# Folding the value bias into the evacuation of the transposed attention output, and the output bias straight into the residual stream

A Trainium2 kernel in raw Bass, reviewed for correctness before it was run.

## The reference

~~~python
import numpy as np
import jax
import jax.numpy as jnp
def _softmax(x, axis=-1):
    return jax.nn.softmax(x, axis=axis)
def _gelu(x):
    return jax.nn.gelu(x, approximate=True)
def _silu(x):
    return jax.nn.silu(x)
def _sigmoid(x):
    return jax.nn.sigmoid(x)
def _layernorm(x, axis=-1, eps=1e-05):
    m = jnp.mean(x, axis=axis, keepdims=True)
    v = jnp.var(x, axis=axis, keepdims=True)
    return (x - m) / jnp.sqrt(v + eps)
def _scatter_add(tgt, idx, src, axis=0):
    return tgt.at[idx].add(src)
def _segment_sum(src, seg, n):
    return jax.ops.segment_sum(src, seg, n)
kernel_name = 'mk_vit_tower_d1_tok_img768_r4_afa6cb'
def setup_inputs(seed: int=0):
    np.random.seed(seed)
    _w = jnp.asarray
    def _rec_inputs():
        import jax
        import jax.numpy as jnp
        _rk = jax.random.key(seed)
        x = -0.000348323 + 0.999952 * jax.random.normal(jax.random.fold_in(_rk, 1), (8, 3, 128, 128), jnp.float32)
        return x
    x = _rec_inputs()
    def _L0_tok_setup():
        import jax, jax.numpy as jnp
        import numpy as np
        PATCH = 16
        DIM = 192
        LN_EPS = 1e-05
        def _spt_forward(x, ln_gamma, ln_beta, w, b):
            B, C, H, W = x.shape
            p = PATCH
            x_right = jnp.pad(x, ((0, 0), (0, 0), (0, 0), (1, 0)))[:, :, :, :-1]
            x_left = jnp.pad(x, ((0, 0), (0, 0), (0, 0), (0, 1)))[:, :, :, 1:]
            x_down = jnp.pad(x, ((0, 0), (0, 0), (1, 0), (0, 0)))[:, :, :-1, :]
            x_up = jnp.pad(x, ((0, 0), (0, 0), (0, 1), (0, 0)))[:, :, 1:, :]
            xc = jnp.concatenate((x, x_right, x_left, x_down, x_up), axis=1)
            C5 = 5 * C
            h, wgrid = (H // p, W // p)
            tokens = xc.reshape(B, C5, h, p, wgrid, p)
            tokens = tokens.transpose(0, 2, 4, 3, 5, 1)
            tokens = tokens.reshape(B, h * wgrid, p * p * C5)
            mean = jnp.mean(tokens, axis=-1, keepdims=True)
            var = jnp.var(tokens, axis=-1, keepdims=True)
            normed = (tokens - mean) * jax.lax.rsqrt(var + LN_EPS) * ln_gamma + ln_beta
            return jnp.einsum('bnd,de->bne', normed, w) + b
        key = jax.random.key(seed)
        k1, k2 = jax.random.split(key)
        B, C, H, W = (32, 3, 96, 96)
        patch_dim = PATCH * PATCH * 5 * C
        x = jax.random.normal(k1, (B, C, H, W), dtype=jnp.float32)
        ln_gamma = jnp.ones((patch_dim,), dtype=jnp.float32)
        ln_beta = jnp.zeros((patch_dim,), dtype=jnp.float32)
        w = jax.random.normal(k2, (patch_dim, DIM), dtype=jnp.float32) * patch_dim ** (-0.5)
        b = jnp.zeros((DIM,), dtype=jnp.float32)
        return {'x': x, 'ln_gamma': ln_gamma, 'ln_beta': ln_beta, 'w': w, 'b': b}
    _L0_tok_all = _L0_tok_setup()
    _L0_tok_in = {k: v for k, v in _L0_tok_all.items() if k in ('ln_gamma', 'ln_beta', 'w', 'b')}
    del _L0_tok_all
    def _L0_attn_setup():
        import jax, jax.numpy as jnp
        import numpy as np
        B, S, D = (2, 512, 192)
        H, STRIDE = (12, 8)
        HD = D // H
        def _stride_mask(S, stride, causal):
            i = jnp.arange(S)[:, None]
            j = jnp.arange(S)[None, :]
            strided = j % stride == 0
            if causal:
                strided = strided & (j <= i)
            return strided | (j == i) | (j == i - 1)
        key = jax.random.key(seed)
        k0, k1, k2 = jax.random.split(key, 3)
        x = jax.random.normal(k0, (B, S, D), dtype=jnp.float32)
        qkv_w = jax.random.normal(k1, (3 * D, D), dtype=jnp.float32) * 0.02
        qkv_b = jnp.zeros((3 * D,), dtype=jnp.float32)
        out_w = jax.random.normal(k2, (D, D), dtype=jnp.float32) * 0.02
        out_b = jnp.zeros((D,), dtype=jnp.float32)
        return {'x': x, 'qkv_w': qkv_w, 'qkv_b': qkv_b, 'out_w': out_w, 'out_b': out_b}
    _L0_attn_all = _L0_attn_setup()
    _L0_attn_in = {k: v for k, v in _L0_attn_all.items() if k in ('qkv_w', 'qkv_b', 'out_w', 'out_b')}
    del _L0_attn_all
    def _L0_ffn_setup():
        import jax, jax.numpy as jnp
        import numpy as np
        E, C, F, K = (8, 192, 768, 2)
        key = jax.random.key(seed)
        k0, k1, k2, k3 = jax.random.split(key, 4)
        B, T = (8, 512)
        return {'x': jax.random.normal(k0, (B, T, C), jnp.float32), 'router_w': jax.random.normal(k1, (E, C), jnp.float32) * 0.02, 'w1': jax.random.normal(k2, (E, C, F), jnp.float32) * 0.02, 'b1': jnp.zeros((E, F), jnp.float32), 'w2': jax.random.normal(k3, (E, F, C), jnp.float32) * 0.02, 'b2': jnp.zeros((E, C), jnp.float32)}
    _L0_ffn_all = _L0_ffn_setup()
    _L0_ffn_in = {k: v for k, v in _L0_ffn_all.items() if k in ('router_w', 'w1', 'b1', 'w2', 'b2')}
    del _L0_ffn_all
    return {'x': x, 'L0_tok_ln_gamma': _L0_tok_in['ln_gamma'], 'L0_tok_ln_beta': _L0_tok_in['ln_beta'], 'L0_tok_w': _L0_tok_in['w'], 'L0_tok_b': _L0_tok_in['b'], 'L0_attn_qkv_w': _L0_attn_in['qkv_w'], 'L0_attn_qkv_b': _L0_attn_in['qkv_b'], 'L0_attn_out_w': _L0_attn_in['out_w'], 'L0_attn_out_b': _L0_attn_in['out_b'], 'L0_ffn_router_w': _L0_ffn_in['router_w'], 'L0_ffn_w1': _L0_ffn_in['w1'], 'L0_ffn_b1': _L0_ffn_in['b1'], 'L0_ffn_w2': _L0_ffn_in['w2'], 'L0_ffn_b2': _L0_ffn_in['b2']}
def reference(x, L0_tok_ln_gamma, L0_tok_ln_beta, L0_tok_w, L0_tok_b, L0_attn_qkv_w, L0_attn_qkv_b, L0_attn_out_w, L0_attn_out_b, L0_ffn_router_w, L0_ffn_w1, L0_ffn_b1, L0_ffn_w2, L0_ffn_b2):
    import jax
    import jax.numpy as jnp
    def _L0_tok_ref(x, ln_gamma, ln_beta, w, b):
        import jax, jax.numpy as jnp
        import numpy as np
        PATCH = 16
        DIM = 192
        LN_EPS = 1e-05
        def _spt_forward(x, ln_gamma, ln_beta, w, b):
            B, C, H, W = x.shape
            p = PATCH
            x_right = jnp.pad(x, ((0, 0), (0, 0), (0, 0), (1, 0)))[:, :, :, :-1]
            x_left = jnp.pad(x, ((0, 0), (0, 0), (0, 0), (0, 1)))[:, :, :, 1:]
            x_down = jnp.pad(x, ((0, 0), (0, 0), (1, 0), (0, 0)))[:, :, :-1, :]
            x_up = jnp.pad(x, ((0, 0), (0, 0), (0, 1), (0, 0)))[:, :, 1:, :]
            xc = jnp.concatenate((x, x_right, x_left, x_down, x_up), axis=1)
            C5 = 5 * C
            h, wgrid = (H // p, W // p)
            tokens = xc.reshape(B, C5, h, p, wgrid, p)
            tokens = tokens.transpose(0, 2, 4, 3, 5, 1)
            tokens = tokens.reshape(B, h * wgrid, p * p * C5)
            mean = jnp.mean(tokens, axis=-1, keepdims=True)
            var = jnp.var(tokens, axis=-1, keepdims=True)
            normed = (tokens - mean) * jax.lax.rsqrt(var + LN_EPS) * ln_gamma + ln_beta
            return jnp.einsum('bnd,de->bne', normed, w) + b
        return _spt_forward(x, ln_gamma, ln_beta, w, b)
    def _L0_attn_ref(x, qkv_w, qkv_b, out_w, out_b):
        import jax, jax.numpy as jnp
        import numpy as np
        B, S, D = (2, 512, 192)
        H, STRIDE = (12, 8)
        HD = D // H
        def _stride_mask(S, stride, causal):
            i = jnp.arange(S)[:, None]
            j = jnp.arange(S)[None, :]
            strided = j % stride == 0
            if causal:
                strided = strided & (j <= i)
            return strided | (j == i) | (j == i - 1)
        Bx, Sx, Dx = x.shape
        qkv = x @ qkv_w.T + qkv_b
        qkv = qkv.reshape(Bx, Sx, 3, H, HD)
        q, k, v = jnp.transpose(qkv, (2, 0, 3, 1, 4))
        scale = HD ** (-0.5)
        attn = jnp.einsum('bhid,bhjd->bhij', q, k) * scale
        mask = _stride_mask(Sx, STRIDE, True)
        attn = jnp.where(mask[None, None], attn, -jnp.inf)
        a = jax.nn.softmax(attn, axis=-1)
        a = jnp.nan_to_num(a, nan=0.0)
        out = jnp.einsum('bhij,bhjd->bhid', a, v)
        out = jnp.transpose(out, (0, 2, 1, 3)).reshape(Bx, Sx, Dx)
        return out @ out_w.T + out_b
    def _L0_ffn_ref(x, router_w, w1, b1, w2, b2):
        import jax, jax.numpy as jnp
        import numpy as np
        E, C, F, K = (8, 192, 768, 2)
        B, T, Cc = x.shape
        flat = x.reshape(-1, Cc)
        logits = flat @ router_w.T
        probs = jax.nn.softmax(logits.astype(jnp.float32), axis=-1)
        top_w, top_i = jax.lax.top_k(probs, K)
        top_w = (top_w / top_w.sum(-1, keepdims=True)).astype(x.dtype)
        out = jnp.zeros_like(flat)
        for e in range(E):
            w_e = jnp.sum(top_w * (top_i == e), axis=-1)[:, None]
            h = jax.nn.gelu(flat @ w1[e] + b1[e], approximate=False)
            out = out + w_e * (h @ w2[e] + b2[e])
        return out.reshape(B, T, Cc)
    h = _L0_tok_ref(x, L0_tok_ln_gamma, L0_tok_ln_beta, L0_tok_w, L0_tok_b)
    h = h + _L0_attn_ref(_layernorm(h, axis=-1), L0_attn_qkv_w, L0_attn_qkv_b, L0_attn_out_w, L0_attn_out_b)
    h = h + _L0_ffn_ref(_layernorm(h, axis=-1), L0_ffn_router_w, L0_ffn_w1, L0_ffn_b1, L0_ffn_w2, L0_ffn_b2)
    return h
_drawn_inputs = setup_inputs
def setup_inputs(seed=0):
    import zlib
    import numpy as np
    out = dict(_drawn_inputs(seed))
    spreads = {'L0_tok_ln_gamma': (1.0, 0.2),
     'L0_tok_ln_beta': (0.0, 0.1),
     'L0_tok_b': (0.0, 0.1),
     'L0_attn_qkv_b': (0.0, 0.288),
     'L0_attn_out_b': (0.0, 0.1),
     'L0_ffn_b1': (0.0, 0.39),
     'L0_ffn_b2': (0.0, 0.1)}
    factors = {}
    for name, (base, spread) in spreads.items():
        noise = np.random.default_rng([zlib.crc32(name.encode()), seed]).standard_normal(out[name].shape)
        drawn = base * np.exp(spread * noise) if base else spread * noise
        out[name] = jnp.asarray(drawn.astype(out[name].dtype))
    for name, factor in factors.items():
        out[name] = (out[name] * factor).astype(out[name].dtype)
    return out
~~~

## The kernel before

This version passed the check below.

Parts that the change does not touch are left out, as marked.

~~~python
from contextlib import ExitStack
import concourse.bass as bass
from concourse import mybir
F32 = mybir.dt.float32
F32R = mybir.dt.float32r
U32 = mybir.dt.uint32
ALU = mybir.AluOpType
ACT = mybir.ActivationFunctionType
AX_X = mybir.AxisListType.X
P = 128
PATCH = 16
LN_EPS = 1e-5
HEADS = 12
STRIDE = 8
NEG = -1e30
def vit_tower(nc, x, tok_gamma, tok_beta, tok_w, tok_b, qkv_w, qkv_b, out_w, out_b,
              router_w, w1, b1, w2, b2, out):
    B, C, IMG, _ = x.shape
    D = tok_w.shape[1]
    E, _, F = w1.shape
    GRID = IMG // PATCH
    S = GRID * GRID
    T = B * S
    TT = T // P
    HD = D // HEADS
    NK = S // STRIDE
    SHIFTS = 5
    FEAT = SHIFTS * C * PATCH * PATCH
    QR = PATCH // 2
    REM = D - P
    FC = F // P
    SPAN = 3 * D + D + E
    OUT0, ROUT0 = 3 * D, 4 * D
    WROWS = 96
    HALO = 112
    NX = 8
    LMH = 2 * D + 2
    HIGH0 = D + 2
    STAGE = 2 * F + FC * D
    assert (D, HD, S, T, E, F) == (192, 16, 64, 512, 8, 768)
    with ExitStack() as ctx:
        def sb(name, shape, dt=F32):
            return ctx.enter_context(nc.sbuf_tensor(name, shape, dt))
        def sem(name):
            return ctx.enter_context(nc.semaphore(name))
        ps = ctx.enter_context(nc.psum_tensor("ps", [P, 8, 512], F32))
# ... lines 47 to 89 left out
        W1H, W1L, W1R, W2S = 0, F, 2 * F, 3 * F
        wsplit = [sb(f"wsplit{i}", [P, 3 * F + FC * 2 * D], F32R) for i in range(2)]
        wlmh = wsplit[1][:, 0:NX * LMH].rearrange("p (k n) -> p k n", k=NX)
        stage0 = sb("stage0", [P, STAGE])
        staged = [stage0[:, :], early[:, 0:STAGE]]
        mcol = sb("mcol", [P, 2, 2])
        u_bias = sb("u_bias", [P, 2, D])
        u_sum, bias_row = u_bias[:, 0], u_bias[:, 1]
        tokb_row = sb("tokb_row", [1, D])
        qkvb_row = sb("qkvb_row", [P, 3 * D])
        outb_row = sb("outb_row", [P, D])
        st4 = sb("st4", [P, 6, TT])
        h_raw = sb("h", [P, TT * D])
        h = h_raw[:, :].rearrange("p (t d) -> p t d", t=TT)
        pick = h_raw[:, 0:2 * HALO].rearrange("p (k n) -> p k n", k=2)
        t_a = sb("t_a", [P, TT, D])
        beta_part = t_a[:, 0]
        raw = sb("raw", [P, 9 * 2 * P])
        wraw = raw[0:WROWS, :].rearrange("p (n d) -> p n d", n=9)
        wat = sb("wat", [P, 3, SPAN], F32R)
        b1raw = sb("b1raw", [E * FC, P])
        b1t = sb("b1t", [P, E * FC])
        bqk = sb("bqk", [P, 4])
        bias_v = sb("bias_v", [P, 2])
        const_row = sb("const_row", [P, D])
        bn = sb("bn", [P, 2, TT, 6])
        mv = sb("mv", [P, 2, TT, 2])
        ve = sb("ve", [P, 2, TT])
        rs = sb("rs", [P, 2, TT])
        norm = sb("norm", [P, TT * 2 * P])
        n1 = n2 = norm[:, :].rearrange("p (t n) -> p t n", t=TT)
        tiles = [a.rearrange("p (w q x) -> p w q x", w=GRID, q=QR)
                 for a in (stage0[:, 0:TT * 2 * P], stage0[:, TT * 2 * P:2 * TT * 2 * P], norm[:, :])]
        nt = sb("nt", [P, 4, T], F32R)
        G, TG = 2, 2 * P
# ... lines 125 to 128 left out
        PROWS = HEADS * (NK + 2)
# ... lines 130 to 136 left out
        NS = NK + 2
# ... lines 138 to 149 left out
        NG = 4
# ... lines 151 to 180 left out
        s_t1, s_t2, s_h = (sem(n) for n in ("s_t1", "s_t2", "s_h"))
        s_bn, s_mv, s_ve, s_rs, s_n, s_ndup = (sem(n) for n in ("s_bn", "s_mv", "s_ve", "s_rs", "s_n", "s_ndup"))
        s_nt, s_nhi, s_nlo = (sem(n) for n in ("s_nt", "s_nhi", "s_nlo"))
        s_qt, s_qtsb, s_kt, s_kbd = (sem(n) for n in ("s_qt", "s_qtsb", "s_kt", "s_kbd"))
        s_vps, s_vbd, s_tok, s_vtok = (sem(n) for n in ("s_vps", "s_vbd", "s_tok", "s_vtok"))
        s_mask, s_maskx, s_prod, s_nearps, s_nearsb, s_sps, s_mx, s_sub, s_exp, s_rden = (
            sem(n) for n in ("s_mask", "s_maskx", "s_prod", "s_nearps", "s_nearsb", "s_sps", "s_mx", "s_sub", "s_exp", "s_rden"))
        s_ptps, s_pt, s_pv, s_nvp, s_nv, s_pvn, s_ao, s_aodup = (
            sem(n) for n in ("s_ptps", "s_pt", "s_pv", "s_nvp", "s_nv", "s_pvn", "s_ao", "s_aodup"))
        s_vbias, s_row, s_hrow, s_at, s_ahi, s_alo, s_op, s_h2 = (
            sem(n) for n in ("s_vbias", "s_row", "s_hrow", "s_at", "s_ahi", "s_alo", "s_op", "s_h2"))
        s_n2t, s_n2hi, s_n2lo = (sem(n) for n in ("s_n2t", "s_n2hi", "s_n2lo"))
        s_rl, s_rlsb, s_rt, s_gsub, s_gexp, s_gtop, s_gidx, s_gate = (
            sem(n) for n in ("s_rl", "s_rlsb", "s_rt", "s_gsub", "s_gexp", "s_gtop", "s_gidx", "s_gate"))
        d_b2, s_b2add = (sem(n) for n in ("d_b2", "s_b2add"))
        s_mm1, s_gelu, s_ghi, s_glo, s_mm2 = (sem(n) for n in ("s_mm1", "s_gelu", "s_ghi", "s_glo", "s_mm2"))
        s_w1hi, s_w2hi, s_w1m, s_w1lo, s_w2lo = (
            sem(n) for n in ("s_w1hi", "s_w2hi", "s_w1m", "s_w1lo", "s_w2lo"))
        s_evl, s_acc, s_dve = (sem(n) for n in ("s_evl", "s_acc", "s_dve"))
        block = ctx.enter_context(nc.Block())
        XB = [1, 2, 3, 4, 5, 6]
        HB = [1, 2, 7, 3]
        HB_OF = [0, 1, None, 2]
        WB = [5, 0, 6, 5]
        EMB0, SQB, UB, BETAB = 1, 6, 0, 7
        NTB, QB, KB, VB, VRB, NB, SB = (6, 5), (2, 4), (1, 3), (6, 5), (1, 6, 3, 5), (2, 4), (0, 7)
        PTB, PVB, ATB, OB, N2B = (2, 4), (0, 7), (1, 6), (2, 4), (3, 5)
        RB, VBB, RTB = 7, 3, 6
        EARLY = 3
        LAG = 3
        HPB = [0, 1, 2, 3]
        AB = [4, 5, 6, 7]
        MERGES = [(0, c, s) for s in range(SHIFTS) for c in (0, 1)]
        MERGES += [(0, 2, 0), (0, 2, 1), (0, 2, 2), (0, 2, 3), "halo 0", (0, 2, 4), "halo 1"]
        MERGES += [(1, c, s) for s in range(1, SHIFTS) for c in (0, 1)]
        MERGES += [(1, 2, s) for s in range(1, SHIFTS)]
        def merged(half, c, s=SHIFTS - 1):
            return MERGES.index((half, c, s)) + 1
        WGROUPS = [(0, 0, 4, 0), (1, 0, 4, 0), (0, 4, 4, 384), (1, 4, 4, 384)]
        XGROUPS = 2 * C
        OFF = [0, 1, -1, PATCH, -PATCH]
# ... lines 222 to 236 left out
        GATHERS = 3
# ... lines 238 to 242 left out
        def split_low_w1(pool, e, slot):
            st, ws = staged[slot], wsplit[slot]
            pool.wait_ge(s_w1hi, e * 2 + 1)
            nc.gpsimd.tensor_tensor(ws[:, W1L:W1L + F], st[:, 0:F], ws[:, W1H:W1H + F].bitcast(F32),
                                    ALU.subtract).then_inc(s_w1m, 1)
            pool.wait_ge(s_w1m, e + 1)
            pool.wait_ge(s_w1hi, e * 2 + 2)
            nc.gpsimd.tensor_tensor(ws[REM:P, W1R:W1R + F], st[REM:P, F:2 * F],
                                    ws[REM:P, W1R:W1R + F].bitcast(F32), ALU.subtract).then_inc(s_w1lo, 1)
            pool.wait_ge(s_w1lo, e + 1)
        def split_low_w2(pool, e, slot):
# ... lines 254 to 257 left out
            nc.gpsimd.tensor_tensor(w2v[:, :, 0:D], st[:, 2 * F:].rearrange("p (c n) -> p c n", c=FC),
                                    w2v[:, :, D:].bitcast(F32), ALU.subtract).then_inc(s_w2lo, 1)
        def copy(o, a):
            return nc.scalar.activation(o, a, ACT.Copy)
        def split_high(slot, part):
            st, ws = staged[slot], wsplit[slot]
            if part < 2:
                to = (W1H, W1R)[part]
                copy(ws[:, to:to + F], st[:, part * F:(part + 1) * F]).then_inc(s_w1hi, 1)
            else:
                c = slice((part - 2) * FC // 2, (part - 1) * FC // 2)
                copy(ws[:, W2S:].rearrange("p (c n) -> p c n", c=FC)[:, c, D:],
                     st[:, 2 * F:].rearrange("p (c n) -> p c n", c=FC)[:, c]).then_inc(s_w2hi, 1)
        def small_dmas(sp):
            def every(ap):
                return ap.unsqueeze(0).broadcast_to([P, ap.shape[0]])
            sp.dma_start(wraw[:, 0:6, 0:D], qkv_w.rearrange("(n p) d -> p n d", p=WROWS)).then_inc(d_small, 16)
            sp.dma_start(wraw[:, 6:8, 0:D], out_w.rearrange("(n p) d -> p n d", p=WROWS)).then_inc(d_small, 16)
            sp.dma_start(wraw[0:E, 8, 0:D], router_w).then_inc(d_small, 16)
            sp.dma_start(b1raw[:], b1.rearrange("e (c p) -> (e c) p", p=P)).then_inc(d_small, 16)
            sp.dma_start(qkvb_row[:], every(qkv_b)).then_inc(d_rows, 16)
            sp.dma_start(outb_row[:], every(out_b)).then_inc(d_rows, 16)
            for n, (o, m) in enumerate(((0, P), (P, REM), (D, P), (D + P, REM))):
                sp.dma_start(bqk[0:m, n:n + 1], qkv_b[o:o + m].unsqueeze(1),
                             allow_slow_non_contiguous=True).then_inc(d_bqk, 16)
            for rows, n, o in ((slice(0, P), 0, 2 * D), (slice(0, REM), 1, 2 * D + P), (slice(REM, P), 1, 2 * D + P)):
                sp.dma_start(bias_v[rows, n:n + 1], qkv_b[o:o + rows.stop - rows.start].unsqueeze(1),
                             allow_slow_non_contiguous=True).then_inc(d_bqk, 16)
        SMALL_DMAS, BQK_DMAS = 4, 7
        def triple(dst, x_of, w_of, x_stationary, first=True, last=True):
# ... lines 288 to 302 left out
        HALO_W_DMAS = 3 * C
# ... lines 304 to 312 left out
        STAGE_DMAS = 4
        @block.sync
        def _(sp):
# ... lines 316 to 330 left out
            for c in range(C):
# ... lines 332 to 335 left out
                sp.dma_start(w_halo[64 + PATCH * c:64 + PATCH * (c + 1)], above_below).then_inc(d_halo_w, 16)
            sp.dma_start(tokb_row[:], tok_b.unsqueeze(0)).then_inc(d_tokb, 16)
            small_dmas(sp)
            sp.wait_ge(s_xt, XGROUPS)
# ... lines 340 to 347 left out
            sp.wait_ge(s_sps, G)
            sp.dma_start(b2_rows, b2.rearrange("e d -> (e d)").unsqueeze(0).broadcast_to([P, E * D])).then_inc(d_b2, 16)
            with sp.Fori(1, E // 2) as i:
                for slot in range(2):
# ... lines 352 to 360 left out
        def _(pool):
# ... lines 362 to 444 left out
                                        neg_half[:, 0:2], ALU.pow).then_inc(s_rs, 1)
            pool.wait_ge(c_ones, 3)
            for g in range(G):
                ts = slice(2 * g, 2 * g + 2)
                pool.wait_ge(s_stat, g + 1)
                nc.gpsimd.tensor_tensor(st4[:, 5, ts], st4[:, 4, ts], neg_half[:, ts], ALU.pow).then_inc(s_pow, 1)
                if g == 0:
                    rstd(0, 0)
            rstd(0, 1)
            pool.wait_ge(s_nlo, G)
            split_low_w1(pool, 0, 0)
            split_low_w2(pool, 0, 0)
            pool.wait_ge(s_n, TT)
            pool.wait_ge(s_row, 1)
            nc.gpsimd.tensor_tensor(h[:, :, :], h[:, :, :], const_row[:, :].unsqueeze(1).broadcast_to([P, TT, D]),
                                    ALU.add).then_inc(s_hrow, 1)
            def near_values(g):
                ts = slice(2 * g, 2 * g + 2)
                pool.wait_ge(s_exp, g + 1)
                for s in range(2):
                    nc.gpsimd.tensor_tensor(part_sum[g][:, s].rearrange("p t (g d) -> p t g d", d=HD),
                                            vv[:, ts, s].rearrange("p t (g d) -> p t g d", d=HD),
                                            pr[:, ts, :, NK + s].unsqueeze(3).broadcast_to([P, 2, HEADS, HD]),
                                            ALU.mult).then_inc(s_nvp, 1)
                pool.wait_ge(s_nvp, 2 * g + 2)
                nc.gpsimd.tensor_tensor(part_sum[g][:, 0], part_sum[g][:, 0], part_sum[g][:, 1],
                                        ALU.add).then_inc(s_nv, 1)
            for g in range(G):
                pool.wait_ge(s_vtok, 2 * g + 2)
# ... lines 474 to 490 left out
        def _(act):
# ... lines 492 to 521 left out
            def small_high(n):
                rem, _, _, col = WGROUPS[n]
                act.wait_ge(s_watps, n + 1)
                width = 384 if col == 0 else SPAN - 384
                copy(wat[:, 2 if rem else 0, col:col + width], ps[:, WB[n], 0:width]).then_inc(s_wathi, 1)
            act.wait_ge(s_m, 1)
            copy(wlmh[:, 0:2 * C, D:D + 2].rearrange("p (h c) k -> p h c k", h=2),
                 mcol[:, :, :].unsqueeze(2).broadcast_to([P, 2, C, 2])).then_inc(s_mw, 1)
            act.wait_ge(c_ones, 3)
            copy(wlmh[0:HALO, 2 * C:NX, D:D + 2],
# ... lines 532 to 562 left out
            act.wait_ge(s_mask, 2)
            copy(mask_x[:], mask[:, :].unsqueeze(1).unsqueeze(1).broadcast_to([P, 2, HEADS, NS])).then_inc(s_maskx, 1)
            act.wait_ge(d_stage[0], 16 * STAGE_DMAS)
            split_high(0, 0)
            split_high(0, 1)
            small_high(3)
            copy(b1t[:], ps[:, WB[3], 400:400 + E * FC]).then_inc(s_wathi, 1)
            split_high(0, 2)
            split_high(0, 3)
            def high_parts(g, ps_ready, banks, dst, done):
                act.wait_ge(ps_ready, g + 1)
                copy(dst[:, 0:4:2, g * TG:(g + 1) * TG],
                     ps[:, banks[g], :].rearrange("p (k t) -> p k t", k=2)).then_inc(done, 1)
            def transposed_q(g):
                cols = slice(g * TG, (g + 1) * TG)
                act.wait_ge(s_qt, g + 1)
                nc.scalar.activation(qt[:, 0, cols], ps[:, QB[g], 0:TG], ACT.Identity,
                                     bias=bqk[:, 0:1]).then_inc(s_qtsb, 1)
                nc.scalar.activation(qt[0:REM, 1, cols], ps[0:REM, QB[g], TG:2 * TG], ACT.Identity,
                                     bias=bqk[0:REM, 1:2]).then_inc(s_qtsb, 1)
            def values(g):
                act.wait_ge(s_tok, 2 * g + 2)
                copy(vv[:, 2 * g:2 * g + 2, 0], ps[:, VB[g], 0:2 * D].rearrange("p (t n) -> p t n", t=2)).then_inc(s_vtok, 2)
            def near_rows(g):
                act.wait_ge(s_nearps, g + 1)
                copy(near_t[:, g], ps[:, NB[g], 0:TG]).then_inc(s_nearsb, 1)
            def exponentials(g):
                act.wait_ge(s_sub, g + 1)
                nc.scalar.activation(pr[:, 2 * g:2 * g + 2], sc[:, 2 * g:2 * g + 2], ACT.Exp,
                                     scale=float(HD) ** -0.5).then_inc(s_exp, 1)
            def transposed_p(g):
                act.wait_ge(s_ptps, g + 1)
                copy(ptsb[:, g * TG:(g + 1) * TG], ps[0:PROWS, PTB[g], 0:TG]).then_inc(s_pt, 1)
            def last_columns_again(which, g, dst):
                for t in (2 * g, 2 * g + 1):
                    act.wait_ge(s_n, which * TT + t + 1)
                    copy(dst[:, t, D:], dst[:, t, P:D]).then_inc(s_ndup, 1)
            last_columns_again(0, 0, n1)
# ... lines 601 to 614 left out
            near_rows(1)
            transposed_p(0)
            split_high(1, 2)
            exponentials(1)
            split_high(1, 3)
            transposed_p(1)
            for g in range(G):
                act.wait_ge(s_ao, g + 1)
                copy(ao[:, 2 * g:2 * g + 2, D:], ao[:, 2 * g:2 * g + 2, P:D]).then_inc(s_aodup, 1)
                high_parts(g, s_at, ATB, aot, s_ahi)
            nc.scalar.activation(table_in[:], neg_half[:, 0:1], ACT.Gelu)
            for g in range(G):
                last_columns_again(1, g, n2)
                high_parts(g, s_n2t, N2B, n2t, s_n2hi)
            def pair(i, last, first=False):
                for j in range(2 * FC):
                    k, f, slot = i * (2 * FC) + j, j % FC, j // FC
                    act.wait_ge(s_mm1, k + 1)
                    nc.scalar.activation(gf[:, j % NG], ps[:, HPB[j % 4], :], ACT.Gelu,
                                         bias=b1t[:, bass.ds(k, 1)]).then_inc(s_gelu, 1)
                    act.wait_ge(s_gelu, k + 1)
                    copy(g_hi[:, j % NG], gf[:, j % NG]).then_inc(s_ghi, 1)
# ... lines 637 to 647 left out
        def _(pe):
# ... lines 649 to 689 left out
            ORDER = (0, 1, 2, 6, 7, 3, 4, 5)
# ... lines 691 to 697 left out
            BETAS = 2 * C * SHIFTS + 3
# ... lines 699 to 782 left out
            def transposes(g, src, ready, count, banks, done, again=None):
# ... lines 784 to 792 left out
                mm.then_inc(done, 1)
            def nx(cols):
                return lambda a: nt[:, a, cols]
            def wx_(cols):
                return lambda b: wat[:, b, cols]
            def transposed_q(g):
                cols = slice(g * TG, (g + 1) * TG)
                triple(ps[:, QB[g], 0:TG], nx(cols), wx_(slice(0, P)), False)
                triple(ps[0:REM, QB[g], TG:2 * TG], nx(cols), wx_(slice(P, D)), False).then_inc(s_qt, 1)
            def transposed_k(g):
                cols = slice(g * TG, (g + 1) * TG)
                triple(ps[:, KB[g], 0:TG], nx(cols), wx_(slice(D, D + P)), False)
                triple(ps[0:REM, KB[g], TG:2 * TG], nx(cols), wx_(slice(D + P, 2 * D)), False).then_inc(s_kt, 1)
            def values(t):
                own = slice(t * P, (t + 1) * P)
# ... lines 808 to 856 left out
                pe.wait_ge(s_pt, g + 1)
                for b in range(4 * g, 4 * g + 4):
                    n = b // 2 % 2
                    mm = nc.tensor.matmul(ps[b % 2 * S:(b % 2 + 1) * S, PVB[g], n * D:(n + 1) * D],
                                          ptsb[:, b * S:(b + 1) * S], vbd[0:PROWS, b], start=True, stop=True)
                mm.then_inc(s_pv, 1)
            def projection(g):
                own = [slice((2 * g + n) * P, (2 * g + n + 1) * P) for n in range(2)]
                w = wx_(slice(OUT0, OUT0 + D))
                pe.wait_ge(s_ahi, g + 1)
                high_products(ps[:, OB[g], 0:D], lambda a: aot[:, a, own[0]], w, True)
                pe.wait_ge(s_alo, g + 1)
                low_products(ps[:, OB[g], 0:D], lambda a: aot[:, a, own[0]], w, True)
                triple(ps[:, OB[g], D:2 * D], lambda a: aot[:, a, own[1]], w, True).then_inc(s_op, 1)
            pe.wait_ge(s_meansq, 1)
            pe.wait_ge(s_watlo, 2)
            pe.wait_ge(s_bias, 1)
            pe.wait_ge(s_watlo, 3)
            for _ in range(6):
                nc.tensor.matmul(ps[:, SB[0], :], xh[:, 0, 0:P], xh[:, 0, :], start=True, stop=True)
            masks(0)
# ... lines 878 to 886 left out
            pe.wait_ge(s_nlo, 1)
            low_products(ps[:, QB[0], 0:TG], nx(first_half), wx_(slice(0, P)))
            triple(ps[0:REM, QB[0], TG:2 * TG], nx(first_half), wx_(slice(P, D)), False).then_inc(s_qt, 1)
            low_products(ps[:, KB[0], 0:TG], nx(first_half), wx_(slice(D, D + P)))
            triple(ps[0:REM, KB[0], TG:2 * TG], nx(first_half), wx_(slice(D + P, 2 * D)), False).then_inc(s_kt, 1)
            pe.wait_ge(s_t2, TT)
            pe.wait_ge(s_watlo, 4)
            pe.wait_ge(s_wathi, 5)
            pe.wait_ge(d_bqk, 16 * BQK_DMAS)
            for n, (col, part) in enumerate(((0, 0), (0, 1), (1, 2))):
                mm = nc.tensor.matmul(ps[:, VBB, 0:D], bias_v[:, col:col + 1].broadcast_to([P, P]),
                                      wat[:, part, OUT0:OUT0 + D].bitcast(F32), start=(n == 0), stop=(n == 2))
            mm.then_inc(s_vbias, 1)
            values(0)
            transposes(1, n1, s_n, lambda t: t + 1, NTB, s_nt, s_ndup)
            values(1)
            strided_scores(0)
            near_by_heads(0)
            pe.wait_ge(s_nhi, 2)
            pe.wait_ge(s_nlo, 2)
            transposed_q(1)
            near_scores(0)
            pe.wait_ge(s_row, 1)
            transposed_k(1)
            values(2)
            values(3)
            strided_scores(1)
            near_by_heads(1)
            repeated_v(0)
            repeated_v(1)
            transposed_p(0)
            near_scores(1)
# ... lines 919 to 1015 left out
        def _(dve):
            def tt(o, a, b, op):
                return nc.vector.tensor_tensor(o, a, b, op)
            for edge in (wsh[0:32, 2, 0], wsh[0:32, 4, 0], wsh[96:P, 1, 1], wsh[96:P, 3, 1]):
# ... lines 1020 to 1030 left out
            def low_pixels(g):
                c, wh = g // 2, g % 2
                dve.wait_ge(s_xt, g + 1)
                src = ps[:, XB[g], :].rearrange("p (w y k b) -> p k b y w", w=4, k=2, b=B)
                def part(tensor):
                    return tensor[:, c:2 * C:C, :].rearrange("p k (b y w) -> p k b y w", b=B, w=GRID)[
                        :, :, :, :, 4 * wh:4 * wh + 4]
                dve.wait_ge(s_xsq, g + 1)
                dve.wait_ge(s_xhi, g + 1)
                tt(part(xl), src, part(xh).bitcast(F32), ALU.subtract).then_inc(s_xlo, 1)
            low_pixels(0)
            dve.wait_ge(d_img[2], 16)
# ... lines 1043 to 1056 left out
            nc.vector.tensor_reduce(mcol[:], gb[:, :, :, 6:8].rearrange("p h s k -> p h k s"), AX_X,
                                    ALU.add).then_inc(s_m, 1)
            dve.wait_ge(c_pool, 2)
            nc.vector.tensor_reduce(first_rows[:], band[:, BAND0:BAND0 + P].rearrange("p (k j) -> p j k", j=32)[:, 0:2],
                                    AX_X, ALU.add).then_inc(s_first, 1)
            halo_rows = x_halo[64:HALO].rearrange("p k (b y w) -> p k b y w", b=B, y=GRID)
            nc.vector.memset(halo_rows[:, 0, :, 0], 0.0).then_inc(s_hedge, 1)
            nc.vector.memset(halo_rows[:, 1, :, GRID - 1], 0.0).then_inc(s_hedge, 1)
            def merge(half, c, s):
# ... lines 1066 to 1071 left out
                else:
# ... lines 1073 to 1076 left out
                    nc.vector.scalar_tensor_tensor(out=dst, in0=src, scalar=gam, in1=dst,
                                                   op0=ALU.mult, op1=ALU.add).then_inc(s_merge, 1)
            def merge_halo(k):
                nc.vector.tensor_scalar(wm_halo[0:HALO, k], w_halo[0:HALO, k], gb_halo[0:HALO, k, 0:1],
                                        None, ALU.mult).then_inc(s_merge, 1)
            def low_weights(n, ch, source, rows):
                dve.wait_ge(s_whi, n)
                tt(wlmh[rows, ch, 0:D], source, wlmh[rows, ch, HIGH0:].bitcast(F32), ALU.subtract).then_inc(s_wlo, 1)
            for s in range(SHIFTS):
                merge(0, 0, s)
# ... lines 1087 to 1090 left out
            tt(picked[0:HALO], ps[0:HALO, UB, 0:60].rearrange("p (k j n) -> p k j n", k=2, j=2),
               column[0:HALO].unsqueeze(2).broadcast_to([HALO, 2, 2, SHIFTS * C]), ALU.mult).then_inc(s_picked, 1)
            merge(0, 2, 1)
            dve.wait_ge(s_picked, 1)
            nc.vector.tensor_reduce(gb_halo[0:HALO], picked[0:HALO], AX_X, ALU.add).then_inc(s_gb, 1)
            low_weights(1, 0, w_sum[:, 0, 0], slice(0, P))
            merge(0, 2, 2)
# ... lines 1098 to 1105 left out
            tt(xl[0:HALO, 2 * C:NX], x_halo[0:HALO], xh[0:HALO, 2 * C:NX].bitcast(F32),
               ALU.subtract).then_inc(s_hlo, 1)
            low_weights(3, 2, w_sum[:, 0, 2], slice(0, P))
            low_weights(4, slice(2 * C, NX), wm_halo[0:HALO], slice(0, HALO))
# ... lines 1110 to 1118 left out
            dve.wait_ge(c_mask, E)
            nc.vector.tensor_reduce(mask[:, 0:NK], tri_p[:], AX_X, ALU.add).then_inc(s_mask, 1)
            nc.vector.tensor_reduce(mask[:, NK:], near[:], AX_X, ALU.min).then_inc(s_mask, 1)
            low_weights(7, C + 2, w_sum[:, 1, 2], slice(0, P))
            def small_low_parts(groups):
                for n in groups:
# ... lines 1125 to 1128 left out
                    tt(wat[rows, 2 if rem else 1, col:col + width], ps[rows, WB[n], 0:width],
                       wat[rows, 2 if rem else 0, col:col + width].bitcast(F32), ALU.subtract).then_inc(s_watlo, 1)
            small_low_parts((0, 1, 2))
            def patch_statistics(g):
# ... lines 1133 to 1138 left out
                link(tt(st4[:, 3, ts], st4[:, 1, ts], st4[:, 2, ts], ALU.subtract))
                nc.vector.tensor_scalar(st4[:, 4, ts], st4[:, 3, ts], LN_EPS, None, ALU.add).then_inc(s_stat, 1)
            def less_mean(g):
                for t in (2 * g, 2 * g + 1):
                    nc.vector.scalar_tensor_tensor(out=t_a[:, t], in0=u_sum, scalar=st4[:, 0, t:t + 1],
                                                   in1=ps[:, EMB0 + t, HIGH0:LMH], op0=ALU.mult,
                                                   op1=ALU.add).then_inc(s_t1, 1)
            def with_low_weights(g):
                for t in (2 * g, 2 * g + 1):
                    dve.wait_ge(s_t1, t + 1)
                    tt(t_a[:, t], t_a[:, t], ps[:, EMB0 + t, 0:D], ALU.add).then_inc(s_t2, 1)
            def embedding(g):
                dve.wait_ge(s_pow, g + 1)
                for t in (2 * g, 2 * g + 1):
                    dve.wait_ge(s_t2, t + 1)
                    nc.vector.scalar_tensor_tensor(out=h[:, t], in0=t_a[:, t], scalar=st4[:, 5, t:t + 1],
                                                   in1=bias_row, op0=ALU.mult, op1=ALU.add).then_inc(s_h, 1)
            def statistics(which, g, src, ready, count):
                for t in (2 * g, 2 * g + 1):
# ... lines 1158 to 1163 left out
                nc.vector.tensor_scalar(ve[:, which, 2 * g:2 * g + 2].unsqueeze(2), mv[:, which, 2 * g:2 * g + 2, 1:2],
                                        LN_EPS, None, ALU.add).then_inc(s_ve, 1)
            def normalised(which, g, src, dst):
                dve.wait_ge(s_rs, which * G + g + 1)
                for t in (2 * g, 2 * g + 1):
                    nc.vector.tensor_scalar(dst[:, t, 0:D], src[:, t], mv[:, which, t, 0:1],
                                            rs[:, which, t:t + 1], ALU.subtract, ALU.mult).then_inc(s_n, 1)
            def low_parts(g, hi_ready, banks, dst, done):
                dve.wait_ge(hi_ready, g + 1)
                cols = slice(g * TG, (g + 1) * TG)
                tt(dst[:, 1:4:2, cols], ps[:, banks[g], :].rearrange("p (k t) -> p k t", k=2),
                   dst[:, 0:4:2, cols].bitcast(F32), ALU.subtract).then_inc(done, 1)
            def key_blocks(g):
                dve.wait_ge(d_bqk, 16 * BQK_DMAS)
                dve.wait_ge(s_kt, g + 1)
                for kbd, m, n, gs_ in ((kbd_a, P, 0, 8), (kbd_b, REM, 1, 4)):
                    keys = ps[0:m, KB[g], n * TG:(n + 1) * TG:STRIDE]
                    nc.vector.scalar_tensor_tensor(
                        out=kbd[0:m, g], in0=keys.unsqueeze(1).broadcast_to([m, gs_, 4 * NK]),
                        scalar=bqk[0:m, 2 + n:3 + n],
                        in1=head_of_row[0:m, 0:gs_].unsqueeze(2).broadcast_to([m, gs_, 4 * NK]),
                        op0=ALU.add, op1=ALU.mult).then_inc(s_kbd, 1)
            patch_statistics(0)
            dve.wait_ge(s_bias, 1)
# ... lines 1188 to 1201 left out
            def near_products(g):
                dve.wait_ge(s_first_cols, 2)
                dve.wait_ge(s_qtsb, 2 * g + 2)
                for n, m in enumerate((P, REM)):
                    for s in range(2):
                        nc.vector.scalar_tensor_tensor(
                            out=qk_prod[0:m, g, s, n, s:TG], in0=ps[0:m, KB[g], n * TG:(n + 1) * TG - s],
                            scalar=bqk[0:m, 2 + n:3 + n], in1=qt[0:m, n, g * TG + s:(g + 1) * TG],
                            op0=ALU.add, op1=ALU.mult).then_inc(s_prod, 1)
            def v_blocks(n):
                dve.wait_ge(s_vps, n + 1)
# ... lines 1213 to 1216 left out
            def scores(g):
# ... lines 1218 to 1222 left out
                tt(sc[:, ts], from_pe, mx[:, ts].unsqueeze(3).broadcast_to([P, 2, HEADS, NS]),
                   ALU.subtract).then_inc(s_sub, 1)
            def denominators(g):
                ts = slice(2 * g, 2 * g + 2)
# ... lines 1227 to 1229 left out
            def outputs(g):
# ... lines 1231 to 1234 left out
                tt(acc_g[:, 1], acc_g[:, 0], ps[:, PVB[g], 0:2 * D].rearrange("p (t n) -> p t n", t=2),
                   ALU.add).then_inc(s_pvn, 1)
                dve.wait_ge(s_pvn, g + 1)
                dve.wait_ge(s_rden, g + 1)
                tt(ao[:, ts, 0:D].rearrange("p t (g d) -> p t g d", d=HD),
                   acc_g[:, 1].rearrange("p t (g d) -> p t g d", d=HD),
                   rden[:, ts].unsqueeze(3).broadcast_to([P, 2, HEADS, HD]), ALU.mult).then_inc(s_ao, 1)
            near_products(0)
            low_parts(1, s_nhi, NTB, nt, s_nlo)
            dve.wait_ge(d_rows, 16)
            dve.wait_ge(s_vbias, 1)
            tt(const_row[:], ps[:, VBB, 0:D], outb_row[:], ALU.add).then_inc(s_row, 1)
            scores(0)
            key_blocks(1)
            near_products(1)
            v_blocks(0)
            v_blocks(1)
            denominators(0)
            scores(1)
            outputs(0)
            v_blocks(2)
            v_blocks(3)
            denominators(1)
            low_parts(0, s_ahi, ATB, aot, s_alo)
            outputs(1)
            def residual(g):
                dve.wait_ge(s_op, g + 1)
                dve.wait_ge(s_hrow, 1)
                ts = slice(2 * g, 2 * g + 2)
                tt(h2[:, ts], h[:, ts], ps[:, OB[g], 0:2 * D].rearrange("p (t n) -> p t n", t=2),
                   ALU.add).then_inc(s_h2, 1)
                statistics(1, g, h2, s_h2, lambda t: t // 2 + 1)
            residual(0)
            low_parts(1, s_ahi, ATB, aot, s_alo)
            normalised(1, 0, h2, n2)
            residual(1)
            low_parts(0, s_n2hi, N2B, n2t, s_n2lo)
            normalised(1, 1, h2, n2)
            low_parts(1, s_n2hi, N2B, n2t, s_n2lo)
            def two_largest():
                dve.wait_ge(s_rt, 1)
                nc.vector.tensor_copy(lg[:, :, :], ps[:, RTB, 0:TT * E].rearrange("p (t e) -> p t e", t=TT))\
                    .then_inc(s_acc, TT)
# ... lines 1278 to 1280 left out
                dve.wait_ge(s_gtop, TT)
                tt(gs[:, 0], top[:, :, 1], top[:, :, 0], ALU.subtract).then_inc(s_gsub, 1)
            def their_experts():
                for t in range(TT):
# ... lines 1285 to 1290 left out
            def gate_values():
# ... lines 1292 to 1295 left out
                for n in range(2):
                    link(tt(oh[:, n], oh[:, n], gs[:, 2 + n].unsqueeze(2).broadcast_to([P, TT, E]), ALU.mult))
                tt(gates[:], oh[:, 0], oh[:, 1], ALU.add).then_inc(s_gate, 1)
                dve.wait_ge(s_gate, 1)
            def add_bias(e, t):
# ... lines 1301 to 1303 left out
                nc.vector.scalar_tensor_tensor(out=acc[:, t], in0=b2_rows[:, bass.ds(e * D, D)],
                                               scalar=gates[:, t, bass.ds(e, 1)], in1=acc[:, t],
                                               op0=ALU.mult, op1=ALU.add).then_inc(s_b2add, 1)
            def low_hidden(i, j):
                dve.wait_ge(s_ghi, i * (2 * FC) + j + 1)
                tt(g_lo[:, j % NG], gf[:, j % NG], g_hi[:, j % NG].bitcast(F32), ALU.subtract).then_inc(s_glo, 1)
            def add_last_expert():
                e = E - 1
                for t in range(TT):
                    dve.wait_ge(s_b2add, e * TT + t + 1)
                    dve.wait_ge(s_mm2, e * (FC * TT) + (FC - 2) * TT + 2 * t + 2)
                    nc.vector.scalar_tensor_tensor(out=acc[:, t], in0=ps[:, AB[t], 0:D],
                                                   scalar=gates[:, t, e:e + 1], in1=acc[:, t],
                                                   op0=ALU.mult, op1=ALU.add).then_inc(s_acc, 1)
            def add_expert(e):
                for t0 in range(0, TT, 2):
                    for t in (t0, t0 + 1):
                        dve.wait_ge(s_b2add, e * TT + t + 1)
                        dve.wait_ge(s_mm2, e * (FC * TT) + (FC - 1) * TT + t + 1)
                        nc.vector.scalar_tensor_tensor(out=t_a[:, t], in0=ps[:, AB[t], 0:D],
                                                       scalar=gates[:, t, bass.ds(e, 1)], in1=acc[:, t],
                                                       op0=ALU.mult, op1=ALU.add).then_inc(s_evl, 1)
                    for t in (t0, t0 + 1):
                        dve.wait_ge(s_evl, e * TT + t + 1)
                        nc.vector.scalar_tensor_tensor(out=acc[:, t], in0=ps[:, AB[t], D:2 * D],
                                                       scalar=gates[:, t, bass.ds(e, 1)], in1=t_a[:, t],
                                                       op0=ALU.mult, op1=ALU.add).then_inc(s_acc, 1)
            def pair(i, last, first=False):
                for slot in range(2):
# ... lines 1333 to 1345 left out
            dve.wait_ge(s_rl, 2)
            nc.vector.tensor_copy(lgt[:], ps[0:E, RB, :]).then_inc(s_rlsb, 1)
            two_largest()
            low_hidden(0, 0)
# ... lines 1350 to 1356 left out
_INS = ["x", "L0_tok_ln_gamma", "L0_tok_ln_beta", "L0_tok_w", "L0_tok_b", "L0_attn_qkv_w", "L0_attn_qkv_b",
        "L0_attn_out_w", "L0_attn_out_b", "L0_ffn_router_w", "L0_ffn_w1", "L0_ffn_b1", "L0_ffn_w2", "L0_ffn_b2"]
def kernel(**inputs):
# ... lines 1360 to 1364 left out
    for name in _INS:
        a = np.ascontiguousarray(inputs[name])
        arrays[f"in_{name}"] = a
        args.append(nc.dram_tensor(f"in_{name}", a.shape, mybir.dt.from_np(a.dtype), kind="ExternalInput").ap())
# ... lines 1369 to 1371 left out
    out = nc.dram_tensor("out", (b, s, d), F32, kind="ExternalOutput").ap()
# ... lines 1373 to 1376 left out
~~~

## The change

The softmax weights of a row sum to one, so the value bias can be added once to the attention output rather than to V. The change adds it while the transposed output leaves PSUM: ScalarE rounds `ps + bias_v` into the high part, and VectorE computes `(ps + bias_v) - high` for the low part. The bias matmuls, `const_row`, `qkvb_row`, `s_vbias`, `s_row` and the use of bank 3 for the bias product then disappear. GpSimd adds `outb_row` to `h` directly, before the first weight split.

~~~diff
--- before.py
+++ after.py
@@ -95,9 +95,8 @@
         mcol = sb("mcol", [P, 2, 2])
         u_bias = sb("u_bias", [P, 2, D])
         u_sum, bias_row = u_bias[:, 0], u_bias[:, 1]
         tokb_row = sb("tokb_row", [1, D])
-        qkvb_row = sb("qkvb_row", [P, 3 * D])
         outb_row = sb("outb_row", [P, D])
         st4 = sb("st4", [P, 6, TT])
         h_raw = sb("h", [P, TT * D])
         h = h_raw[:, :].rearrange("p (t d) -> p t d", t=TT)
@@ -110,9 +109,8 @@
         b1raw = sb("b1raw", [E * FC, P])
         b1t = sb("b1t", [P, E * FC])
         bqk = sb("bqk", [P, 4])
         bias_v = sb("bias_v", [P, 2])
-        const_row = sb("const_row", [P, D])
         bn = sb("bn", [P, 2, TT, 6])
         mv = sb("mv", [P, 2, TT, 2])
         ve = sb("ve", [P, 2, TT])
         rs = sb("rs", [P, 2, TT])
@@ -186,10 +184,10 @@
         s_mask, s_maskx, s_prod, s_nearps, s_nearsb, s_sps, s_mx, s_sub, s_exp, s_rden = (
             sem(n) for n in ("s_mask", "s_maskx", "s_prod", "s_nearps", "s_nearsb", "s_sps", "s_mx", "s_sub", "s_exp", "s_rden"))
         s_ptps, s_pt, s_pv, s_nvp, s_nv, s_pvn, s_ao, s_aodup = (
             sem(n) for n in ("s_ptps", "s_pt", "s_pv", "s_nvp", "s_nv", "s_pvn", "s_ao", "s_aodup"))
-        s_vbias, s_row, s_hrow, s_at, s_ahi, s_alo, s_op, s_h2 = (
-            sem(n) for n in ("s_vbias", "s_row", "s_hrow", "s_at", "s_ahi", "s_alo", "s_op", "s_h2"))
+        s_hrow, s_at, s_ahi, s_alo, s_op, s_h2 = (
+            sem(n) for n in ("s_hrow", "s_at", "s_ahi", "s_alo", "s_op", "s_h2"))
         s_n2t, s_n2hi, s_n2lo = (sem(n) for n in ("s_n2t", "s_n2hi", "s_n2lo"))
         s_rl, s_rlsb, s_rt, s_gsub, s_gexp, s_gtop, s_gidx, s_gate = (
             sem(n) for n in ("s_rl", "s_rlsb", "s_rt", "s_gsub", "s_gexp", "s_gtop", "s_gidx", "s_gate"))
         d_b2, s_b2add = (sem(n) for n in ("d_b2", "s_b2add"))
@@ -204,9 +202,9 @@
         WB = [5, 0, 6, 5]
         EMB0, SQB, UB, BETAB = 1, 6, 0, 7
         NTB, QB, KB, VB, VRB, NB, SB = (6, 5), (2, 4), (1, 3), (6, 5), (1, 6, 3, 5), (2, 4), (0, 7)
         PTB, PVB, ATB, OB, N2B = (2, 4), (0, 7), (1, 6), (2, 4), (3, 5)
-        RB, VBB, RTB = 7, 3, 6
+        RB, RTB = 7, 6
         EARLY = 3
         LAG = 3
         HPB = [0, 1, 2, 3]
         AB = [4, 5, 6, 7]
@@ -274,9 +272,8 @@
             sp.dma_start(wraw[:, 0:6, 0:D], qkv_w.rearrange("(n p) d -> p n d", p=WROWS)).then_inc(d_small, 16)
             sp.dma_start(wraw[:, 6:8, 0:D], out_w.rearrange("(n p) d -> p n d", p=WROWS)).then_inc(d_small, 16)
             sp.dma_start(wraw[0:E, 8, 0:D], router_w).then_inc(d_small, 16)
             sp.dma_start(b1raw[:], b1.rearrange("e (c p) -> (e c) p", p=P)).then_inc(d_small, 16)
-            sp.dma_start(qkvb_row[:], every(qkv_b)).then_inc(d_rows, 16)
             sp.dma_start(outb_row[:], every(out_b)).then_inc(d_rows, 16)
             for n, (o, m) in enumerate(((0, P), (P, REM), (D, P), (D + P, REM))):
                 sp.dma_start(bqk[0:m, n:n + 1], qkv_b[o:o + m].unsqueeze(1),
                              allow_slow_non_contiguous=True).then_inc(d_bqk, 16)
@@ -450,15 +447,15 @@
                 nc.gpsimd.tensor_tensor(st4[:, 5, ts], st4[:, 4, ts], neg_half[:, ts], ALU.pow).then_inc(s_pow, 1)
                 if g == 0:
                     rstd(0, 0)
             rstd(0, 1)
+            pool.wait_ge(s_n, TT)
+            pool.wait_ge(d_rows, 16)
+            nc.gpsimd.tensor_tensor(h[:, :, :], h[:, :, :], outb_row[:, :].unsqueeze(1).broadcast_to([P, TT, D]),
+                                    ALU.add).then_inc(s_hrow, 1)
             pool.wait_ge(s_nlo, G)
             split_low_w1(pool, 0, 0)
             split_low_w2(pool, 0, 0)
-            pool.wait_ge(s_n, TT)
-            pool.wait_ge(s_row, 1)
-            nc.gpsimd.tensor_tensor(h[:, :, :], h[:, :, :], const_row[:, :].unsqueeze(1).broadcast_to([P, TT, D]),
-                                    ALU.add).then_inc(s_hrow, 1)
             def near_values(g):
                 ts = slice(2 * g, 2 * g + 2)
                 pool.wait_ge(s_exp, g + 1)
                 for s in range(2):
@@ -572,8 +569,13 @@
             def high_parts(g, ps_ready, banks, dst, done):
                 act.wait_ge(ps_ready, g + 1)
                 copy(dst[:, 0:4:2, g * TG:(g + 1) * TG],
                      ps[:, banks[g], :].rearrange("p (k t) -> p k t", k=2)).then_inc(done, 1)
+            def high_outputs(g):
+                act.wait_ge(s_at, g + 1)
+                for k in range(2):
+                    nc.scalar.activation(aot[:, 2 * k, g * TG:(g + 1) * TG], ps[:, ATB[g], k * TG:(k + 1) * TG],
+                                         ACT.Identity, bias=bias_v[:, k:k + 1]).then_inc(s_ahi, 1)
             def transposed_q(g):
                 cols = slice(g * TG, (g + 1) * TG)
                 act.wait_ge(s_qt, g + 1)
                 nc.scalar.activation(qt[:, 0, cols], ps[:, QB[g], 0:TG], ACT.Identity,
@@ -620,9 +622,9 @@
             transposed_p(1)
             for g in range(G):
                 act.wait_ge(s_ao, g + 1)
                 copy(ao[:, 2 * g:2 * g + 2, D:], ao[:, 2 * g:2 * g + 2, P:D]).then_inc(s_aodup, 1)
-                high_parts(g, s_at, ATB, aot, s_ahi)
+                high_outputs(g)
             nc.scalar.activation(table_in[:], neg_half[:, 0:1], ACT.Gelu)
             for g in range(G):
                 last_columns_again(1, g, n2)
                 high_parts(g, s_n2t, N2B, n2t, s_n2hi)
@@ -862,11 +864,11 @@
                 mm.then_inc(s_pv, 1)
             def projection(g):
                 own = [slice((2 * g + n) * P, (2 * g + n + 1) * P) for n in range(2)]
                 w = wx_(slice(OUT0, OUT0 + D))
-                pe.wait_ge(s_ahi, g + 1)
+                pe.wait_ge(s_ahi, 2 * g + 2)
                 high_products(ps[:, OB[g], 0:D], lambda a: aot[:, a, own[0]], w, True)
-                pe.wait_ge(s_alo, g + 1)
+                pe.wait_ge(s_alo, 2 * g + 2)
                 low_products(ps[:, OB[g], 0:D], lambda a: aot[:, a, own[0]], w, True)
                 triple(ps[:, OB[g], D:2 * D], lambda a: aot[:, a, own[1]], w, True).then_inc(s_op, 1)
             pe.wait_ge(s_meansq, 1)
             pe.wait_ge(s_watlo, 2)
@@ -892,12 +894,8 @@
             pe.wait_ge(s_t2, TT)
             pe.wait_ge(s_watlo, 4)
             pe.wait_ge(s_wathi, 5)
             pe.wait_ge(d_bqk, 16 * BQK_DMAS)
-            for n, (col, part) in enumerate(((0, 0), (0, 1), (1, 2))):
-                mm = nc.tensor.matmul(ps[:, VBB, 0:D], bias_v[:, col:col + 1].broadcast_to([P, P]),
-                                      wat[:, part, OUT0:OUT0 + D].bitcast(F32), start=(n == 0), stop=(n == 2))
-            mm.then_inc(s_vbias, 1)
             values(0)
             transposes(1, n1, s_n, lambda t: t + 1, NTB, s_nt, s_ndup)
             values(1)
             strided_scores(0)
@@ -905,9 +903,8 @@
             pe.wait_ge(s_nhi, 2)
             pe.wait_ge(s_nlo, 2)
             transposed_q(1)
             near_scores(0)
-            pe.wait_ge(s_row, 1)
             transposed_k(1)
             values(2)
             values(3)
             strided_scores(1)
@@ -1172,8 +1169,15 @@
                 dve.wait_ge(hi_ready, g + 1)
                 cols = slice(g * TG, (g + 1) * TG)
                 tt(dst[:, 1:4:2, cols], ps[:, banks[g], :].rearrange("p (k t) -> p k t", k=2),
                    dst[:, 0:4:2, cols].bitcast(F32), ALU.subtract).then_inc(done, 1)
+            def low_outputs(g):
+                cols = slice(g * TG, (g + 1) * TG)
+                for k in range(2):
+                    dve.wait_ge(s_ahi, 2 * g + k + 1)
+                    nc.vector.scalar_tensor_tensor(out=aot[:, 2 * k + 1, cols], in0=ps[:, ATB[g], k * TG:(k + 1) * TG],
+                                                   scalar=bias_v[:, k:k + 1], in1=aot[:, 2 * k, cols].bitcast(F32),
+                                                   op0=ALU.add, op1=ALU.subtract).then_inc(s_alo, 1)
             def key_blocks(g):
                 dve.wait_ge(d_bqk, 16 * BQK_DMAS)
                 dve.wait_ge(s_kt, g + 1)
                 for kbd, m, n, gs_ in ((kbd_a, P, 0, 8), (kbd_b, REM, 1, 4)):
@@ -1240,11 +1244,8 @@
                    acc_g[:, 1].rearrange("p t (g d) -> p t g d", d=HD),
                    rden[:, ts].unsqueeze(3).broadcast_to([P, 2, HEADS, HD]), ALU.mult).then_inc(s_ao, 1)
             near_products(0)
             low_parts(1, s_nhi, NTB, nt, s_nlo)
-            dve.wait_ge(d_rows, 16)
-            dve.wait_ge(s_vbias, 1)
-            tt(const_row[:], ps[:, VBB, 0:D], outb_row[:], ALU.add).then_inc(s_row, 1)
             scores(0)
             key_blocks(1)
             near_products(1)
             v_blocks(0)
@@ -1254,9 +1255,9 @@
             outputs(0)
             v_blocks(2)
             v_blocks(3)
             denominators(1)
-            low_parts(0, s_ahi, ATB, aot, s_alo)
+            low_outputs(0)
             outputs(1)
             def residual(g):
                 dve.wait_ge(s_op, g + 1)
                 dve.wait_ge(s_hrow, 1)
@@ -1264,9 +1265,9 @@
                 tt(h2[:, ts], h[:, ts], ps[:, OB[g], 0:2 * D].rearrange("p (t n) -> p t n", t=2),
                    ALU.add).then_inc(s_h2, 1)
                 statistics(1, g, h2, s_h2, lambda t: t // 2 + 1)
             residual(0)
-            low_parts(1, s_ahi, ATB, aot, s_alo)
+            low_outputs(1)
             normalised(1, 0, h2, n2)
             residual(1)
             low_parts(0, s_n2hi, N2B, n2t, s_n2lo)
             normalised(1, 1, h2, n2)
~~~

## The check

The check is the build for the chip, then a run in the instruction-level simulator with its race detector on. The run must end, and the outputs must be finite and agree with the reference within bounds. The ways it can end:

A. it passes
B. a data race: two accesses to the same memory (SBUF, PSUM or DRAM) that nothing orders, a PSUM bank conflict among them
C. a semaphore race: a wait that different increments can meet, or an increment or clear that is not ordered with a wait and can change what the wait sees
D. deadlock or hang: instructions wait on each other for ever, whether the build finds the cycle, the simulator stops, or the run times out
E. NaN or inf turns up in an output or on the way
F. wrong values: finite, but they differ from the reference by more than the check allows
G. a read of memory that was never written or still holds another tile's data, or an access out of bounds
H. the build refuses the kernel: no space, an operand or instruction that the hardware rules do not allow, or a check of the builder such as low-precision accumulation
I. the chip stops the program with an error

## The review, before the run

**Algebra and layout.** `values` copies V without bias, so the bias enters once. Column 0 of `bias_v` holds features 0–127. Column 1 holds features 128–191 in rows 0–63 and again in rows 64–127, which matches the duplicated columns `ao[:, :, D:]` after the transpose. The projection thus yields `W_out·b_v`, and `outb_row` supplies the rest. The low part is `(ps + bias) - hi` in fp32, so the split keeps its accuracy. Safe.

**Shapes and dtypes.** `aot[:, 2 * k, ...]` and `ps[:, ATB[g], k * TG:(k + 1) * TG]` are both [128, 256]. Each `scalar_tensor_tensor` has one PSUM tensor input, and all operands start at partition 0. `Identity` with a column bias is already used in `transposed_q`. Safe.

**Counts.** `s_ahi` rises twice per g. PE waits for 2 and 4; VectorE waits for 1, 2, 3, 4. `s_alo` also rises twice per g, and PE waits for 2 and 4. Each semaphore has one incrementing engine. `d_rows` now has one visible DMA of 16 and a wait of 16, cleaner than before.

**`bias_v` arrival.** PE keeps `pe.wait_ge(d_bqk, 16 * BQK_DMAS)` ahead of the transposes that raise `s_at`, so ScalarE is ordered after all seven DMAs. VectorE waits in `key_blocks`. Safe.

**The moved `h` update.** `pool.wait_ge(s_n, TT)` follows all four first-norm reads of `h`. Those need only `rstd(0, 0)` and `rstd(0, 1)`, both issued earlier on Pool, so there is no cycle. `residual` still waits for `s_hrow`.

**The removed `s_row` wait.** Bank 3 held embedding tile 2 and is rewritten by `transposed_k(1)`. PE has passed `s_t2 >= TT` and `s_nlo >= 2` by then. The second comes from the VectorE instruction that stood just before the removed `const_row` add. Safe.

**Least trusted place: `high_outputs` against `low_outputs`.** The old `high_parts` read the whole bank in one ScalarE instruction, and VectorE waited for it to end. Two ScalarE instructions now read the same bank: columns 0–255, then 256–511. VectorE waits with `dve.wait_ge(s_ahi, 2 * g + k + 1)`.

For g = 0, k = 0 that threshold is 1, reached when the first ScalarE read ends. VectorE may then read columns 0–255 of bank 1 while ScalarE reads columns 256–511 of bank 1, over all 128 partitions. No wait orders those two instructions in either direction. For g = 1 the same holds in bank 6 at threshold 3.

The columns are disjoint and both sides only read, so this is no byte hazard. The Trainium skill's "PSUM — Partial Sum Buffer" page nevertheless says two engines must not be in one bank and quadrant at once. It includes ScalarE reads against VectorE reads and disjoint columns, and calls for guarding by bank and quadrant rather than by address.

Elsewhere the kernel appears to respect this. `low_pixels` waits for both `s_xsq` and `s_xhi` before reading its bank, although its arithmetic needs only `xh`. The new code lacks the equivalent, which would be waiting for `2 * g + 2` before the first VectorE read.

Timing does not close it. VectorE reaches `low_outputs(0)` after `denominators(1)` and may already be waiting when `s_ahi` becomes 1. The second ScalarE read of 256 columns lasts hundreds of nanoseconds. The remaining doubt is whether the detector counts two reads of one bank as a conflict.

**After the projection.** PE waits for full `s_ahi` and `s_alo` counts, so later reuse of banks 1 and 6 is ordered.

Chances: A 36%, B 55%, C 2%, D 2%, E 0.5%, F 2%, G 1%, H 1%, I 0.5%.

Forecast: B

## The result

The version failed with a data race.

~~~text
PsumBankConflict: PSUM bank conflict (core 0): DVE READ(ps) and the earlier Activation READ(ps) both use PSUM bank 1, partitions 0-31, and nothing orders them: the earlier instruction is Activation instruction #78 and engine DVE is only synchronized with Activation instructions through #77. Two engines may not access one 2048-byte PSUM bank within the same 32-partition quadrant at the same time, reads included and whether or not their bytes overlap (here partitions 0-127 on Activation and 0-127 on DVE): the bank is one single-ported RAM per partition and the hardware does not arbitrate. On trn2 the NEFF runs to completion and NRT reports TRAINIUM_NC_ERROR_TYPE_PSUM_COLLISION (NRT_EXEC_COMPLETED_WITH_ERR, code 1004), a colliding read can return corrupted data and a colliding Activation or DVE write is mostly dropped; measured for every pairing of a PE write, an Activation read or write and a DVE read or write in one block, clean across quadrants and across banks. Order the two with a semaphore wait, or put them on different banks. (neuron-cc's scheduler fences such pairs, in a pass concourse does not run; Tile serializes the accesses to each PSUM bank.)
Prior Instruction I-533 : ACT Activation out=[dt.float32r@big_r_set+1024:[[8192, 128], [1, 256]]] in=[dt.float32@ps_set+768:[[4096, 128], [1, 256]], dt.float32@bias_v_set+1:[[2, 128], [1, 1]], 1, 0] func=ActivationFunctionType.Identity  update:S[s_ahi]++1
Current Instruction I-2050 : DVE TensorScalarPtr wait:S[s_ahi]>=1 out=[dt.float32r@big_r_set+512:[[8192, 128], [1, 256]]] in=[dt.float32@ps_set+512:[[4096, 128], [1, 256]], dt.float32@bias_v_set:[[2, 128], [1, 1]], dt.float32@big_r_set:[[8192, 128], [1, 256]]] op0=AluOpType.add reverse0=False op1=AluOpType.subtract reverse1=False apply_transpose=False is_tensor_scalar_addr=False is_scalar_tensor_tensor=True is_tensor_tensor_scan=False negate_second_output=False  update:S[s_alo]++1
~~~

## The repair

A later version passed the same check. Against the failing version:

~~~diff
--- before.py
+++ after.py
@@ -1166,20 +1166,20 @@
                     nc.vector.tensor_scalar(dst[:, t, 0:D], src[:, t], mv[:, which, t, 0:1],
                                             rs[:, which, t:t + 1], ALU.subtract, ALU.mult).then_inc(s_n, 1)
             def low_parts(g, hi_ready, banks, dst, done):
                 dve.wait_ge(hi_ready, g + 1)
                 cols = slice(g * TG, (g + 1) * TG)
                 tt(dst[:, 1:4:2, cols], ps[:, banks[g], :].rearrange("p (k t) -> p k t", k=2),
                    dst[:, 0:4:2, cols].bitcast(F32), ALU.subtract).then_inc(done, 1)
             def low_outputs(g):
                 cols = slice(g * TG, (g + 1) * TG)
+                dve.wait_ge(s_ahi, 2 * g + 2)
                 for k in range(2):
-                    dve.wait_ge(s_ahi, 2 * g + k + 1)
                     nc.vector.scalar_tensor_tensor(out=aot[:, 2 * k + 1, cols], in0=ps[:, ATB[g], k * TG:(k + 1) * TG],
                                                    scalar=bias_v[:, k:k + 1], in1=aot[:, 2 * k, cols].bitcast(F32),
                                                    op0=ALU.add, op1=ALU.subtract).then_inc(s_alo, 1)
             def key_blocks(g):
                 dve.wait_ge(d_bqk, 16 * BQK_DMAS)
                 dve.wait_ge(s_kt, g + 1)
                 for kbd, m, n, gs_ in ((kbd_a, P, 0, 8), (kbd_b, REM, 1, 4)):
                     keys = ps[0:m, KB[g], n * TG:(n + 1) * TG:STRIDE]
                     nc.vector.scalar_tensor_tensor(
~~~

## Why

**The fault.** The old evacuation of the transposed output used one ScalarE instruction per `g`. `high_parts` copied the whole bank `ps[:, banks[g], :]` and raised `s_ahi` once. `low_parts` waited for `g + 1`, so VectorE began only after ScalarE had left the bank.

The change needs a different bias column for each half, so `high_outputs` issues two ScalarE instructions. Each reads `ps[:, ATB[g], k * TG:(k + 1) * TG]` and ends in `.then_inc(s_ahi, 1)`. Both halves lie in one bank: `TG` is 256 fp32 columns, and the bank holds 512.

`low_outputs` was split the same way, with `dve.wait_ge(s_ahi, 2 * g + k + 1)` inside the loop over `k`. That wait orders VectorE after the ScalarE instruction with the same `k`. It suffices for the bytes of `aot[:, 2 * k, cols]`, which VectorE reads as `in1`. It does not suffice for the PSUM bank.

**How the message arises.** `ATB` is `(1, 6)`, so `g = 0` uses bank 1, which starts at element 512 of `ps`.

1. ScalarE with `k = 0` reads columns 0–255 of bank 1 and raises `s_ahi` to 1.
2. ScalarE with `k = 1` reads from `ps_set+768`, which is 512 + 256. This is `I-533`, called Activation instruction #78; its `bias_v_set+1` confirms `k = 1`.
3. VectorE with `k = 0` waits for `S[s_ahi]>=1` and reads from `ps_set+512`. This is `I-2050`.

Of these two ScalarE reads, step 3 waits for step 1 alone, hence "only synchronized with Activation instructions through #77". Nothing orders step 3 against step 2. Both span partitions 0–127 of bank 1, so every quadrant is shared, and the check counts reads against reads.

By the same arithmetic, `g = 1` has the same gap in bank 6: the threshold for `k = 0` is 3, while the second ScalarE read raises `s_ahi` to 4. The message names only bank 1. For `k = 1` the thresholds are 2 and 4, which already cover both ScalarE reads.

**The repair.** It deletes the wait inside the loop and puts `dve.wait_ge(s_ahi, 2 * g + 2)` before it. The thresholds become 2 for `g = 0` and 4 for `g = 1`. Both ScalarE reads of the bank have then completed before VectorE's first read of it. The wait follows the completion increments of the very instructions that read the bank, so this is a cure and not a way round the check.

Nothing else differs between the two versions. The bias in the evacuation, the moved `h` update, the removed `const_row` path and PE's waits at `2 * g + 2` are all unchanged, and the repaired version passed the check. They were therefore not at fault.

**What is not settled.** The message shows a missing order, not that the two reads overlapped in time. The cost of the later start on VectorE is not measured. Placing the two halves in different banks would also meet the rule, but that was not run.

## On a chip

The fault can show there when the two reads overlap in time: the Trainium skill's "PSUM — Partial Sum Buffer" page reports that a ScalarE read against a VectorE read in one bank and quadrant, even at disjoint columns, raised `PSUM_COLLISION` (status 1004) and mostly returned wrong data to the colliding readers. The tool message states the same rule; whether these two instructions would overlap in a given run was not shown.

## The review in hindsight

The review found the fault and chose the right letter. The deciding step was to test the threshold of `dve.wait_ge(s_ahi, 2 * g + k + 1)` against everything ScalarE still had to read in the bank, rather than against the half VectorE wanted. With `g = 0, k = 0` the threshold is 1, and the second ScalarE read of bank 1 is left unordered. That is the pair the tool named, and the wait proposed there, `2 * g + 2` before the first VectorE read, is the one the repair uses.

One flaw is the weight given to "The remaining doubt is whether the detector counts two reads of one bank as a conflict". The PSUM page cited just above it already counts reads against reads, with a measurement, and the check lists a PSUM bank conflict among the data races. A 36% chance of a pass was generous after that.

## What to carry to other kernels

When one instruction that empties a PSUM bank is split into several, recount every wait of another engine on that bank: check that it, or some other order, covers every access of the first engine to the bank, not only the part whose bytes are needed. Disjoint columns, and reads on both sides, do not make it safe within one bank and 32-partition quadrant. A per-piece wait that pipelines two engines therefore calls for a check of whether the pieces share a bank and quadrant; where they do, the first engine's later pieces have to be ordered against the second engine's earlier ones too.
